# A change to a kernel

A Trainium2 kernel in raw Bass. Each change is traced through the code before it is run; then its result is given, and at the end why.

## The inputs

From the reference program:

~~~python
kernel_name = 'mk_vit_tower_postln_d4_tok_img1024_r4_c03c64'
~~~

The reference program's inputs, by name, type and shape:

~~~text
x: float32 [32, 3, 128, 128]
L0_tok_W: float32 [256, 768]
L0_tok_b: float32 [256]
L0_attn_qkv_w: float32 [768, 256]
L0_attn_q_norm_w: float32 [16]
L0_attn_q_norm_b: float32 [16]
L0_attn_k_norm_w: float32 [16]
L0_attn_k_norm_b: float32 [16]
L0_attn_proj_w: float32 [256, 256]
L0_attn_proj_b: float32 [256]
L0_ffn_norm_scale: float32 [256]
L0_ffn_w_router: float32 [8, 256]
L0_ffn_w_up: float32 [8, 1408, 256]
L0_ffn_w_down: float32 [8, 256, 704]
L1_attn_Wq: float32 [256, 256]
L1_attn_Wk: float32 [256, 256]
L1_attn_Wv: float32 [256, 256]
L1_attn_Wo: float32 [256, 256]
L1_attn_Wbet: float32 [256, 16]
L1_attn_Wf: float32 [256, 16]
L1_attn_norm_w: float32 [256]
L1_ffn_W_r: float32 [256, 256]
L1_ffn_W_k: float32 [256, 256]
L1_ffn_W_v: float32 [256, 256]
L1_ffn_mu_r: float32 [256]
L1_ffn_mu_k: float32 [256]
L2_attn_w_qkv: float32 [768, 256]
L2_attn_w_out: float32 [256, 256]
L2_ffn_controller: float32 [256, 16, 4]
L2_ffn_f1: float32 [256, 16, 4, 64]
L2_ffn_f2: float32 [16, 4, 64, 256]
L2_ffn_bias: float32 [16, 4, 64]
L3_attn_W: float32 [256, 256]
L3_attn_b: float32 [256]
L3_ffn_weight_int8: int8 [256, 256]
L3_ffn_weight_scale: float32 [256, 1]
L3_ffn_bias: float32 [256]
~~~

## The kernel

This version passes the check below. Parts that the changes do not touch are left out, as marked.

~~~python
from contextlib import ExitStack
import concourse.bass as bass
from concourse import mybir
ALU = mybir.AluOpType
ACT = mybir.ActivationFunctionType
AX = mybir.AxisListType
F32 = mybir.dt.float32
BF16 = mybir.dt.bfloat16
I32 = mybir.dt.int32
U32 = mybir.dt.uint32
I8 = mybir.dt.int8
P = 128
D = 256
# ... lines 14 to 16 left out
T = IMAGES * TOK // P
PAIR = 2
TURNS = T // PAIR
HEADS = 16
# ... lines 21 to 26 left out
E = 8
# ... lines 28 to 35 left out
GPT = P // GROUP
# ... lines 37 to 39 left out
    def __init__(self, eng, sem, turn=0, per=0):
        self.eng, self.sem, self.base, self.n = eng, sem, turn * per, 0
# ... lines 42 to 119 left out
def attention_act(act, sem, turn, p, s, B, stage, scale):
# ... lines 121 to 129 left out
    if stage in ("exp_a", "exp_b"):
# ... lines 131 to 133 left out
        for k in range(2):
            r = 2 * half + k
            ins = act.activation(pt[:, r, :, :], B[r].rearrange("p (c n) -> p c n", c=HC), ACT.Exp, scale=scale)
# ... lines 137 to 164 left out
def score_matmuls(pe, S, QT, KT, masks=None):
    if masks is not None:
        for r in range(HR):
            pe.matmul(S[:, r, 0:2 * KEYS], masks[0], masks[1], start=True, stop=False, skip_group_check=True)
    for hf in range(DC):
        for r in range(HR):
            rows = slice(SLOT * r, SLOT * (r + 1))
            for i in range(2):
                at = slice(i * TOK, (i + 1) * TOK)
                ins = pe.matmul(S[at, r, hf * KEYS:(hf + 1) * KEYS], QT[rows, hf, at],
                                KT[rows, hf, i, :, :].rearrange("p e k -> p (e k)"),
                                start=masks is None, stop=True, skip_group_check=True)
# ... lines 177 to 205 left out
def vit_tower(nc, io, out):
    ctx = ExitStack()
    with ctx:
        def sb(name, shape, dt=F32, where=ctx):
            return where.enter_context(nc.sbuf_tensor(name, shape, dt))
        banks = ctx.enter_context(nc.psum_tensor("banks", [P, 8, 512], F32))
        H = sb("H", [P, T, D])
        ident = sb("ident", [P, P])
        ident_bf = sb("ident_bf", [P, P], BF16)
        minus_half = sb("minus_half", [P, 2 * HEADS])
# ... lines 216 to 219 left out
        io["out"] = out
        def first_constants(sp):
            sp.dma_start(ident[:, :], io["ident"]).then_inc(loaded, 16)
            sp.dma_start(ident_bf[:, :], io["ident_bf"]).then_inc(loaded, 16)
        gate = sb("gate", [P, 2, T])
        const = routing_constants(nc, ctx)
        which = sb("which", [P, T, 8], U32)
        scores = sb("scores", [P, 2, T, E])
        scores_all, top = scores[:, 0, :, :], scores[:, 1, :, :]
        def fetch_constants(sp):
            for name in const:
                sp.dma_start(const[name][:], io[name]).then_inc(const_in, 16)
        embed_and_first_attention(nc, io, banks, H, ident, minus_half, loaded, scores_all, top, which, xn_rows, fetch_constants,
                                  first_constants)
        vit_rest(nc, io, banks, H, ident, ident_bf, minus_half, const, const_in, scores_all, top, which, gate, xn_rows,
                 token_rows, scores)
def rsqrt_pool(pool, sem_in, value, ap, half, sem_out):
    pool.wait_ge(sem_in, value)
    pool.tensor_tensor(ap, ap, half, ALU.pow).then_inc(sem_out, 1)
def embed_and_first_attention(nc, io, banks, H, ident, minus_half, loaded, scores_all, top, which, xn_rows, fetch_constants, first_constants):
    with ExitStack() as ctx:
        def sb(name, shape, dt=F32):
            return ctx.enter_context(nc.sbuf_tensor(name, shape, dt))
        sem = Sems(nc, ctx, "a")
# ... lines 244 to 277 left out
        stats = sb("stats", [P, 6])
        agg = sb("agg", [P, 2])
# ... lines 280 to 301 left out
        third = [(b_proj, "proj_b"), (w_proj, "proj_w"), (rms_w, "rms_w"), (w_router, "router_w")]
# ... lines 303 to 307 left out
        with nc.Block() as block:
            @block.sync
            def _(sp):
                def load(t):
                    sp.dma_start(patches[t % SLOTS_IN][:, :, :], io["patches"][t, :, :, :]
                                 ).then_inc(sem(f"patches{t % SLOTS_IN}"), 16)
                for dst, name in first:
                    sp.dma_start(dst[:], io[name]).then_inc(sem("first_weights"), 16)
                load(0)
                first_constants(sp)
                for dst, name in second:
                    sp.dma_start(dst[:], io[name]).then_inc(sem("second_weights"), 16)
                load(1)
                for dst, name in third:
                    sp.dma_start(dst[:], io[name]).then_inc(sem("third_weights"), 16)
# ... lines 323 to 337 left out
            def _(pool):
                pool.wait_ge(sem("third_weights"), 16 * len(third))
                pool.wait_ge(sem("half_set"), 1)
                def residual(t):
# ... lines 342 to 344 left out
                    pool.tensor_tensor(xb[t % 3][:, :], H[:, t, :], b_proj[:, :], ALU.add).then_inc(sem("biased"), 1)
                def ln_rstd(t):
                    pool.wait_ge(sem("ln_var"), t + 1)
                    pool.tensor_tensor(agg[:, 1:2], agg[:, 1:2], minus_half[:, 0:1], ALU.pow).then_inc(sem("ln_rstd"), 1)
                def rms_rstd(t):
                    pool.wait_ge(sem("rms_ready"), t + 1)
                    pool.tensor_tensor(ss[:, :], ss[:, :], minus_half[:, 0:1], ALU.pow).then_inc(sem("rms_rstd"), 1)
                ticks([(0, residual), (2, ln_rstd), (2, rms_rstd)])
            @block.tensor
            def _(pe):
# ... lines 355 to 372 left out
                def turn_h(t):
                    pe.wait_ge(sem("h_made"), t + 1)
                    transposes(pe, halves(HTB), H[:, t, :], ident[:, :], DC).then_inc(sem("hT_made"), 1)
# ... lines 376 to 442 left out
                pe.wait_ge(sem("third_weights"), 16 * len(third))
# ... lines 444 to 456 left out
            def _(act):
# ... lines 458 to 470 left out
                def exponent(t):
                    act.wait_ge(sem("shifted"), t + 1)
                    act.activation(probs[:, :], probs[:, :], ACT.Exp, scale=HD ** -0.5).then_inc(sem("probs"), 1)
                def head_guess(t):
# ... lines 475 to 477 left out
                    act.activation(log_var[:, :], hs[:, :], ACT.Ln, bias=head_eps[:, :], scale=1.0 / HD
                                   ).then_inc(sem("head_log"), 1)
                    act.wait_ge(sem("head_log"), t + 1)
                    act.activation(guess[:, :], log_var[:, :], ACT.Exp, scale=-0.5).then_inc(sem("head_guess"), 1)
# ... lines 482 to 498 left out
                def copy_qk(t):
                    act.wait_ge(sem("qkT_made"), t + 1)
                    act.activation(QT[:, :, :], halves(QKT[:, 0:D]), ACT.Identity, bias=head_w[:, 1:2],
                                   scale=head_w[:, 0:1]).then_inc(sem("qT_copied"), 1)
                    for e in range(2):
                        ins = act.activation(KT[:, :, :, e, :].rearrange("p c i k -> p (c i) k"),
                                             QKT[:, D:2 * D].rearrange("p (c k) -> p c k", k=TOK), ACT.Identity,
                                             bias=k_cols[:, 1, e:e + 1], scale=k_cols[:, 0, e:e + 1])
                    ins.then_inc(sem("kT_copied"), 1)
                def rms(t):
# ... lines 509 to 511 left out
                    act.activation(sq2[:, :], H[:, t, :], ACT.Square, accum_out=ss[:, :]).then_inc(sem("rms_sum"), 1)
# ... lines 513 to 518 left out
            def _(dve):
                def embedded(t):
                    dve.wait_ge(sem("embedded"), t + 1)
                    dve.tensor_tensor(H[:, t, :], X, b_tok[:, :], ALU.add).then_inc(sem("h_made"), 1)
                def add(t):
# ... lines 524 to 527 left out
                    dve.bn_stats(stats[:, :], r[:, :]).then_inc(sem("ln_stats"), 1)
                    dve.wait_ge(sem("ln_stats"), t + 1)
                    dve.bn_aggr(agg[:, :], stats[:, :]).then_inc(sem("ln_agg"), 1)
                    dve.wait_ge(sem("ln_agg"), t + 1)
                    dve.tensor_scalar(agg[:, 1:2], agg[:, 1:2], 1e-5, None, ALU.add).then_inc(sem("ln_var"), 1)
                def shift(t):
# ... lines 534 to 551 left out
                def normed(t):
                    dve.wait_ge(sem("ln_rstd"), t + 1)
                    dve.tensor_scalar(H[:, t, :], r[:, :], agg[:, 0:1], agg[:, 1:2], ALU.subtract, ALU.mult
# ... lines 555 to 585 left out
                def scaled(t):
                    dve.wait_ge(sem("rms_rstd"), t + 1)
                    dve.scalar_tensor_tensor(out=xn_all[:, t, :], in0=H[:, t, :], scalar=ss[:, :], in1=rms_w[:, :],
# ... lines 589 to 604 left out
                dve.memset(minus_half[:, :], -0.5).then_inc(sem("half_set"), 1)
# ... lines 606 to 619 left out
                for c in range(DC):
                    ins = dve.tensor_tensor(heads[:, c, :, :], heads[:, c, :, :], bcast(w_mean[:, c, :], 2, HD),
                                            ALU.subtract)
# ... lines 623 to 627 left out
                dve.wait_ge(sem("third_weights"), 16 * len(third))
                ticks([(0, embedded), (2, add), (1, shift), (0, head_sums), (2, normed), (0, scale_heads), (1, copy_PT),
# ... lines 630 to 635 left out
LOT = PAIRS // 4
ACT_LOT = 3
# ... lines 638 to 640 left out
    def sb(name, shape, dt=F32):
        return ctx.enter_context(nc.sbuf_tensor(name, shape, dt))
# ... lines 643 to 647 left out
def expert_layer(nc, ctx, sem, io, banks, ident, const, const_in, scores_all, top, which, gate, xn_rows, token_rows,
                 early_loads):
    def sb(name, shape, dt=F32):
        return ctx.enter_context(nc.sbuf_tensor(name, shape, dt))
# ... lines 652 to 660 left out
    both = sb("both", [P, T, E], BF16)
# ... lines 662 to 704 left out
    def sync(sp):
        sp.wait_ge(sem("tile_at"), 1)
        for j in range(USED):
# ... lines 708 to 713 left out
            sp.dma_start(w_up[p][:, :, :], io["up_w"][:, bass.ds(e, 1), :, :].rearrange("p e c n -> p (e c) n")
# ... lines 715 to 717 left out
    def gpsimd(pool):
        def fetch_down(j):
# ... lines 720 to 723 left out
            pool.dma_start(w_down[p][:, :, :],
                           io["down_w"][:, bass.ds(e, 1), :, :].rearrange("p e c n -> p (e c) n")
# ... lines 726 to 766 left out
    def tensor(pe):
# ... lines 768 to 825 left out
        m = both[:, :, :].rearrange("p t e -> p (t e)")
# ... lines 827 to 856 left out
    def scalar(act):
# ... lines 858 to 889 left out
        for i in range(LOT):
            ins = act.activation(distance[:, i, :], const["row_no"][:, :], ACT.Square, scale=-1.0,
                                 bias=row[:, ACT_LOT * LOT + i:ACT_LOT * LOT + i + 1])
        ins.then_inc(sem("distance"), 1)
        act.wait_ge(sem("slot_hot"), 1)
        act.activation(named[:, 1, :, :], slot_hot[:, :, :], ACT.Copy, scale=const["lane"][:, 0:1]
                       ).then_inc(sem("lane_named"), 1)
        act.wait_ge(sem("distance"), 1)
        act.activation(row_hot[:, ACT_LOT * LOT:PAIRS, :], distance[:, :, :], ACT.Relu, scale=-1.0, bias=1.0
# ... lines 899 to 912 left out
    def choose_slots(dve, tally):
# ... lines 914 to 920 left out
        dve.tensor_tensor(both[:, :, :], hot[:, 0, :, :], hot[:, 1, :, :], ALU.add).then_inc(sem("both_hot"), 1)
        dve.tensor_tensor(shifted[:, :, :], scores_all[:, :, :], bcast(top[:, :, 0], 2, E), ALU.subtract
                          ).then_inc(sem("scores_shifted"), 1)
        dve.tensor_tensor(gate[:, 1, :], top[:, :, 1], top[:, :, 0], ALU.subtract).then_inc(sem("tops_shifted"), 1)
# ... lines 925 to 934 left out
        tally.mark(dve.tensor_tensor(tiles_before[:, :, :], tiles_before[:, :, :], per_tile[:, :, :], ALU.subtract))
# ... lines 936 to 942 left out
        tally.mark(dve.tensor_tensor(starts[:, :, :], ends[:, :, :], need[:, :, :], ALU.subtract))
# ... lines 944 to 946 left out
        tally.mark(dve.tensor_tensor(odd_first[:, :], starts[:, 0, :], starts[:, 1, :], ALU.subtract))
        tally.mark(dve.scalar_tensor_tensor(out=odds_from[:, :], in0=ends[:, 1, E - 1:E], scalar=2.0, in1=whole[:, :],
                                            op0=ALU.mult, op1=ALU.subtract))
# ... lines 950 to 957 left out
        tally.mark(dve.tensor_tensor(parts[:, 1, :], need[:, 0, :], need[:, 1, :], ALU.subtract))
# ... lines 959 to 961 left out
        tally.mark(dve.scalar_tensor_tensor(out=jump[:, :], in0=odd_at[:, :], scalar=float(TOK), in1=ends_at[:, :],
                                            op0=ALU.mult, op1=ALU.subtract))
# ... lines 964 to 986 left out
    def name_rows(dve, tally):
        tally.mark(dve.tensor_scalar(slot_at[:, :], slot[:, :], WHOLE, WHOLE, ALU.add, ALU.subtract))
        tally.settle()
        tally.mark(dve.scalar_tensor_tensor(out=row[:, :], in0=slot[:, :], scalar=MIDDLE, in1=slot_at[:, :], op0=ALU.add,
                                            op1=ALU.subtract))
# ... lines 992 to 998 left out
        dve.tensor_tensor(row[:, :], row[:, :], upper[:, :], ALU.subtract).then_inc(sem("row"), 1)
# ... lines 1000 to 1070 left out
def vit_rest(nc, io, banks, H, ident, ident_bf, minus_half, const, const_in, scores_all, top, which, gate, xn_rows,
             token_rows, spare):
# ... lines 1073 to 1075 left out
    with ExitStack() as ctx:
        def sb(name, shape, dt=F32):
            return ctx.enter_context(nc.sbuf_tensor(name, shape, dt))
        sem = Sems(nc, ctx, "f")
# ... lines 1080 to 1088 left out
        def fetch_weights(sp):
            for name in weights:
                sp.dma_start(weights[name], io[name]).then_inc(sem("middle_weights"), 16)
# ... lines 1092 to 1113 left out
        with ExitStack() as work:
# ... lines 1115 to 1117 left out
            with ExitStack() as buffers:
                experts = expert_layer(nc, buffers, work_sem, io, banks, ident, const, const_in, scores_all, top, which, gate,
                                       xn_rows, token_rows, lambda sp: [load(sp) for load in loads])
            delta = delta_layer(nc, work_sem, io, banks, H, ident, minus_half, token_rows, gate, chains, rates, front,
# ... lines 1122 to 1154 left out
        def fetch_experts(sp):
            for g in range(EARLY):
                sp.dma_start(f1[g][:, :, :, :], io["f1"][g]).then_inc(f_in[g], 16)
                sp.dma_start(f2[g][:, :, :], io["f2"][g]).then_inc(f_in[g], 16)
# ... lines 1159 to 1161 left out
        middle_layers(nc, io, banks, H, ident, ident_bf, minus_half, keep, perm_t, sel, weights, next_o,
                      [sem(f"o_in{p}") for p in range(SLOTS_IN)], fetch_experts)
        last_layers(nc, io, banks, H, ident, ident_bf, minus_half, sel, perm_t, f1, f2, f_in, inter, res_x, spare)
# ... lines 1165 to 1174 left out
def delta_front_buffers(nc, ctx):
    def sb(name, shape, dt=F32):
        return ctx.enter_context(nc.sbuf_tensor(name, shape, dt))
    ng = IMAGES // CG * TOK
    return {"w": sb("w_delta", [P, DC, 3 * D]), "w_rate": sb("w_rate", [P, DC, 2 * HEADS]), "ys": sb("ys", [P, YS, 2, D]),
            "stats": [sb(f"stats_d{p}", [P, 6]) for p in range(2)], "agg": sb("agg_d", [P, T, 2]),
            "shift": sb("shift_d", [P, T]),
# ... lines 1182 to 1184 left out
    def sb(name, shape, dt=F32):
        return ctx.enter_context(nc.sbuf_tensor(name, shape, dt))
# ... lines 1187 to 1193 left out
def delta_layer(nc, sem, io, banks, H, ident, minus_half, token_rows, gate, chains, rates, front, chain, all_sent,
# ... lines 1195 to 1198 left out
    stats, agg, shift, xT = (front[n] for n in ("stats", "agg", "shift", "xT"))
# ... lines 1200 to 1252 left out
    def early_loads(sp):
        sp.dma_start(w[:, :, :], io["delta_w"]).then_inc(sem("weights"), 16)
        sp.dma_start(w_rate[:, :, :], io["rate_w"]).then_inc(sem("weights"), 16)
# ... lines 1256 to 1308 left out
    def tensor(pe):
        def turn(t):
# ... lines 1311 to 1313 left out
            transposes(pe, turned_bank(t), H[:, t, :], ident[:, :], DC).then_inc(sem("xT_made"), 1)
# ... lines 1315 to 1432 left out
    def scalar(act):
        def norm(t):
            act.wait_ge(sem("ln_shift"), t + 1)
            act.activation(H[:, t, :], H[:, t, :], ACT.Identity, bias=shift[:, t:t + 1],
                           scale=agg[:, t, 1:2]).then_inc(sem("ln_done"), 1)
# ... lines 1438 to 1460 left out
        def rates_of(g):
# ... lines 1462 to 1464 left out
            act.activation(rate_made[:, :], rate_bank(), ACT.Tanh, scale=0.5).then_inc(sem("rate_made"), 1)
# ... lines 1466 to 1473 left out
        def scaled_values(t, dst):
            for g in range(CG):
                ins = act.activation(dst[:, g, :], v[:, g, :, t], ACT.Copy, scale=rn[:, g, t:t + 1])
# ... lines 1477 to 1482 left out
        def fade(t, h):
# ... lines 1484 to 1487 left out
            for g in (2 * h, 2 * h + 1):
                ins = act.activation(S[t % 2][:, g, :, :].rearrange("p v k -> p (v k)"),
                                     S[(t + 1) % 2][:, g, :, :].rearrange("p v k -> p (v k)"), ACT.Copy,
                                     scale=rate[:, g, 1, t:t + 1])
# ... lines 1492 to 1501 left out
        def mean_out():
            act.wait_ge(sem("o_summed"), 1)
            act.activation(n2[:, :, summed_early], o_n2(), ACT.Identity, scale=1.0 / HD, bias=small[:, 0:1]
                           ).then_inc(sem("on_mean"), 1)
        def guess(at, n):
            act.activation(rn[:, :, at], n2[:, :, at], ACT.Ln).then_inc(sem("on_log"), 1)
            act.wait_ge(sem("on_log"), n)
            act.activation(rn[:, :, at], rn[:, :, at], ACT.Exp, scale=-0.5).then_inc(sem("on_guess"), 1)
# ... lines 1510 to 1611 left out
    def vector(dve):
        once = Tally(dve, sem("dve_once"))
        def collect(t):
            p, x = t % 2, H[:, t, :]
# ... lines 1616 to 1622 left out
            dve.bn_stats(stats[p][:, :], x).then_inc(sem("ln_stats"), 1)
            dve.wait_ge(sem("ln_stats"), t + 1)
            dve.bn_aggr(agg[:, t, :], stats[p][:, :]).then_inc(sem("ln_agg"), 1)
            dve.wait_ge(sem("ln_agg"), t + 1)
            dve.tensor_scalar(agg[:, t, 1:2], agg[:, t, 1:2], 0.25e-5, None, ALU.add).then_inc(sem("ln_var"), 1)
# ... lines 1628 to 1729 left out
    def gpsimd(pool):
        def rstd(t):
            pool.wait_ge(sem("ln_var"), t + 1)
            pool.tensor_tensor(agg[:, t, 1:2], agg[:, t, 1:2], minus_half[:, 0:1], ALU.pow
                               ).then_inc(sem("ln_rstd"), 1)
            pool.wait_ge(sem("ln_rstd"), t + 1)
            pool.tensor_scalar(shift[:, t:t + 1], agg[:, t, 0:1], agg[:, t, 1:2], -1.0, ALU.mult, ALU.mult
# ... lines 1737 to 1829 left out
def middle_layers(nc, io, banks, H, ident, ident_bf, minus_half, keep, perm_t, sel, weights, next_o, o_in, fetch_more):
    with ExitStack() as ctx:
        def sb(name, shape, dt=F32):
            return ctx.enter_context(nc.sbuf_tensor(name, shape, dt))
        sem = Sems(nc, ctx, "b")
# ... lines 1835 to 1838 left out
        r1, r2, r3 = (sb(f"r{n}", [P, D]) for n in (1, 2, 3))
        stats = [sb(f"stats_b{n}", [P, 6]) for n in range(3)]
        agg = [sb(f"agg_b{n}", [P, 2]) for n in range(3)]
# ... lines 1842 to 1886 left out
        with nc.Block() as block:
# ... lines 1888 to 1895 left out
            def _(pool):
                def difference(t):
# ... lines 1898 to 1902 left out
                    pool.tensor_tensor(diff[:, :, :, :].rearrange("p c i t -> p (c i) t"), now, old, ALU.subtract
# ... lines 1904 to 1909 left out
                def rstd(n):
                    def step(t):
                        pool.wait_ge(sem(f"ln{n}_var"), t + 1)
                        pool.tensor_tensor(agg[n][:, 1:2], agg[n][:, 1:2], minus_half[:, 0:1], ALU.pow
                                           ).then_inc(sem(f"ln{n}_rstd"), 1)
# ... lines 1915 to 1917 left out
            def _(pe):
# ... lines 1919 to 1947 left out
                def turn_x3(t):
# ... lines 1949 to 1953 left out
                    transposes(pe, halves(X3T), H[:, t, :], ident[:, :], DC).then_inc(sem("x3T_made"), 1)
# ... lines 1955 to 1959 left out
                def select(t):
# ... lines 1961 to 1965 left out
                    for c in range(DC):
                        for k in range(2):
                            rows = slice(k * TOK, (k + 1) * TOK)
                            ins = pe.matmul(banks[:, 2 + k, c * D:(c + 1) * D], H[rows, t, c * P:(c + 1) * P],
# ... lines 1970 to 2031 left out
            def _(act):
# ... lines 2033 to 2043 left out
                def gates(t):
# ... lines 2045 to 2049 left out
                    act.activation(gate[:, :], R, ACT.Tanh, scale=0.5).then_inc(sem("r_gate"), 1)
# ... lines 2051 to 2055 left out
                def exponent(t):
                    act.wait_ge(sem("shifted"), t + 1)
                    act.activation(probs[:, :], probs[:, :], ACT.Exp, scale=HD ** -0.5).then_inc(sem("probs"), 1)
# ... lines 2059 to 2070 left out
                def copy_qk(t):
# ... lines 2072 to 2075 left out
                    for e in range(2):
                        ins = act.activation(KT[:, :, :, e, :].rearrange("p c i k -> p (c i) k"),
                                             QKT[:, D:2 * D].rearrange("p (c k) -> p c k", k=TOK), ACT.Copy,
                                             scale=parity[:, e:e + 1])
# ... lines 2080 to 2098 left out
            def _(dve):
                def statistics(n, r, t):
                    dve.wait_ge(sem(f"added{n}"), t + 1)
                    dve.bn_stats(stats[n][:, :], r[:, :]).then_inc(sem(f"ln{n}_stats"), 1)
                    dve.wait_ge(sem(f"ln{n}_stats"), t + 1)
                    dve.bn_aggr(agg[n][:, :], stats[n][:, :]).then_inc(sem(f"ln{n}_agg"), 1)
                    dve.wait_ge(sem(f"ln{n}_agg"), t + 1)
                    dve.tensor_scalar(agg[n][:, 1:2], agg[n][:, 1:2], 1e-5, None, ALU.add
                                      ).then_inc(sem(f"ln{n}_var"), 1)
                def normed(n, dst, r, t):
                    dve.wait_ge(sem(f"ln{n}_rstd"), t + 1)
                    dve.tensor_scalar(dst, r[:, :], agg[n][:, 0:1], agg[n][:, 1:2], ALU.subtract, ALU.mult
                                      ).then_inc(sem(f"ln{n}_done"), 1)
                def add_out(t):
                    dve.wait_ge(sem("projected"), t + 1)
                    dve.tensor_tensor(r3[:, :], OUTP, x2[t % 3][:, :], ALU.add).then_inc(sem("added2"), 1)
                    statistics(2, r3, t)
# ... lines 2116 to 2125 left out
                def shift(t):
# ... lines 2127 to 2134 left out
                def normed_out(t):
                    normed(2, H[:, t, :], r3, t)
                def add_delta(t):
# ... lines 2138 to 2140 left out
                    dve.tensor_tensor(r1[:, :], OP, H[:, t, :], ALU.add).then_inc(sem("added0"), 1)
                    statistics(0, r1, t)
# ... lines 2143 to 2158 left out
                def normed_delta(t):
                    normed(0, x1[t % 2][:, :], r1, t)
                def add_mixed(t):
# ... lines 2162 to 2165 left out
                    dve.wait_ge(sem("gated"), t + 1)
                    dve.scalar_tensor_tensor(out=r2[:, :], in0=gated[:, :], scalar=0.5, in1=x1[t % 2][:, :],
                                             op0=ALU.mult, op1=ALU.add).then_inc(sem("added1"), 1)
                    statistics(1, r2, t)
                def divide(t):
                    dve.wait_ge(sem("o_made"), t + 1)
                    dve.reciprocal(den[:, :], out_view(O)[:, :, HD]).then_inc(sem("den"), 1)
                    dve.wait_ge(sem("den"), t + 1)
                    if t:
                        dve.wait_ge(sem("oT_made"), t)
                    dve.tensor_tensor(per_head(o[:, :]), out_view(O)[:, :, 0:HD], bcast(den[:, :], 2, HD), ALU.mult
                                      ).then_inc(sem("o_divided"), 1)
                def spread_perm(t):
                    dve.wait_ge(sem("perm_turned"), t + 1)
                    if t >= 2:
                        dve.wait_ge(sem("selected"), t - 1)
                    dve.tensor_tensor(spread[t % 2][:, :, :], bcast(PERM[:, 0:ME], 1, 4), bcast(in_quad[:, :], 2, ME),
                                      ALU.mult).then_inc(sem("spread"), 1)
                def normed_mixed(t):
                    if t >= 3:
                        dve.wait_ge(sem("added2"), t - 2)
                    normed(1, x2[t % 3][:, :], r2, t)
                ticks([(4, add_out), (1, mix), (4, normed_out), (3, shift), (0, add_delta), (4, permutation),
                       (3, copy_PT), (0, normed_delta), (1, add_mixed), (3, divide), (4, spread_perm),
                       (1, normed_mixed)])
def last_layers(nc, io, banks, H, ident, ident_bf, minus_half, sel, perm_t, f1, f2, f_in, inter, res, spare):
    with ExitStack() as ctx:
        def sb(name, shape, dt=F32):
            return ctx.enter_context(nc.sbuf_tensor(name, shape, dt))
        sem = Sems(nc, ctx, "z")
        mote_bias = sb("mote_bias", [P, ME // 2])
        own = sb("own", [P, P])
        inner = [sb(f"inner{p}", [P, 2, T * GPT]) for p in range(2)]
        w_lam = sb("w_lam", [P, DC, D])
        b_lam = sb("b_lam", [P, DC])
        back = [sb(f"back{p}", [P, GPT // 2, D]) for p in range(BACKS)]
        r1 = [sb(f"r1_e{p}", [P, D]) for p in range(2)]
        r2 = [sb(f"r2_e{p}", [P, D]) for p in range(2)]
        x = [sb(f"x_e{p}", [P, D]) for p in range(4)]
        xT = [sb(f"xT_e{p}", [P, DC, 2, TOK + 1]) for p in range(2)]
# ... lines 2206 to 2212 stand in the diff
        scale = sb("scale_q", [P, 1])
        inv = sb("inv_q", [P, 1])
        w8 = sb("w8", [P, DC, D // 4], I32)
# ... lines 2216 to 2226 stand in the diff
        def stored_before(q):
            return 16 * (q // 3)
        def flat(ap):
            return ap.rearrange("p c n -> p (c n)")
        def mixed_bank(t):
            return banks[:, t % 2, 0:D]
        def turned_bank(t):
            return banks[:, 2 + t % 2, 0:D]
        def lam_bank(t):
            return banks[:, 4 + t % 2, 0:D]
        def scanned_bank(t):
            return banks[:, 6 + t % 2, 0:D]
        def q_bank(t):
            return banks[:, t % 2, 0:D]
        def segments(ap):
            return ap.rearrange("p c i t -> p (c i) t")
        def spread(ap):
            return ap.rearrange("p (s t) -> p s t", t=TOK)
        def halves(ap):
            return ap.rearrange("p (c n) -> p c n", c=DC)
        def ticks(steps, last):
            for tick in range(T + last):
                for lag, step in steps:
                    if 0 <= tick - lag < T:
                        step(tick - lag)
        with nc.Block() as block:
            @block.sync
            def _(sp):
                sp.dma_start(mote_bias[:], io["mote_bias"]).then_inc(sem("mote_bias"), 16)
                sp.dma_start(own[:], io["own_tok"]).then_inc(sem("own"), 16)
                for g in range(EARLY, 4):
                    sp.dma_start(f1[g][:, :, :, :], io["f1"][g]).then_inc(f_in[g], 16)
                    sp.dma_start(f2[g][:, :, :], io["f2"][g]).then_inc(f_in[g], 16)
                for dst, name in weights:
                    sp.dma_start(dst[:], io[name]).then_inc(sem("weights"), 16)
                def first_back(quads):
                    for p in range(3):
                        sp.wait_ge(sem(f"stored{p}"), 16 * len(range(p, quads.stop, 3)))
                    at = slice(4 * quads.start, 4 * quads.stop)
                    for g in range(2):
                        sp.dma_start(back[0][g * ME + at.start:g * ME + at.stop, :, :], inter[0:GPT, at, :]
                                     .rearrange("(k g) e d -> g e k d", g=2)[g]).then_inc(sem("back0"), 16)
                for q in range(QUADS):
                    sp.wait_ge(sem("res_low"), q + 1)
                    sp.wait_ge(sem("res_high"), q + 1)
                    sp.dma_start(inter[:, 4 * q:4 * q + 4, :], res[q % 3][:, :, :]).then_inc(sem(f"stored{q % 3}"), 16)
                    if q == QUADS - 3:
                        first_back(range(0, SPLIT))
                first_back(range(SPLIT, QUADS))
                for t in range(1, T):
                    if t >= BACKS:
                        sp.wait_ge(sem("mixed_back"), t - BACKS + 1)
                    sp.dma_start(back[t % BACKS][:, :, :], inter[t * GPT:(t + 1) * GPT, :, :]
# ... lines 2280 to 2286 stand in the diff
            def _(pe):
                def hidden(q):
                    if q % 4 == 0:
                        pe.wait_ge(f_in[q // 4], 32)
                    if q >= 2:
                        pe.wait_ge(sem("inner"), q - 1)
                    for j in range(2):
                        for c in range(DC):
                            for h in range(2):
                                e = 4 * q + 2 * j + h
                                ins = pe.matmul(banks[h * FE:(h + 1) * FE, q % 2, j * P:(j + 1) * P],
                                                f1[q // 4][:, e % 16, c, :], sel[:, c, e, :], start=(c == 0),
                                                stop=(c == 1), skip_group_check=True)
                    ins.then_inc(sem("inner_sums"), 1)
                def expert_out(q):
                    pe.wait_ge(sem("inner"), q + 1)
                    if q >= 3:
                        pe.wait_ge(sem("res_low"), q - 2)
                        pe.wait_ge(sem("res_high"), q - 2)
                    for j in range(2):
                        for h in range(2):
                            rows = slice(h * FE, (h + 1) * FE)
                            ins = pe.matmul(banks[:, 2 + 2 * (q % 3) + h, j * D:(j + 1) * D], inner[q % 2][rows, j, :],
                                            f2[q // 4][rows, 2 * (q % 4) + j, :], start=True, stop=True,
                                            skip_group_check=True)
                    ins.then_inc(sem("expert_out"), 1)
                def mix_back(t):
                    pe.wait_ge(sem(f"back{t % BACKS}"), 16 * (t // BACKS) + (64 if t % BACKS == 0 else 16))
                    pe.wait_ge(sem("owned"), t + 1)
                    if t >= 2:
                        pe.wait_ge(sem("ln1_done"), t - 1)
                    pe.matmul(mixed_bank(t), ident[:, :], H[:, t, :], start=True, stop=False, skip_group_check=True)
                    for k in range(GPT // 2):
                        at = slice(k * 2 * GROUP, (k + 1) * 2 * GROUP)
                        ins = pe.matmul(mixed_bank(t)[at, :], perm_t[:, t, at], back[t % BACKS][:, k, :], start=False,
                                        stop=True, skip_group_check=True, tile_position=(0, k * 2 * GROUP))
                    ins.then_inc(sem("mixed_back"), 1)
                def turn_x(t):
                    pe.wait_ge(sem("ln1_done"), t + 1)
                    if t >= 2:
                        pe.wait_ge(sem("xT_copied"), t - 1)
                    transposes(pe, halves(turned_bank(t)), x[t % 4], ident[:, :], DC).then_inc(sem("xT_made"), 1)
# ... lines 2329 to 2337 left out
                def turn_y(t):
# ... lines 2339 to 2341 left out
                    for c in range(DC):
                        for i in range(2):
                            ins = pe.matmul(scanned_bank(t)[i * TOK:(i + 1) * TOK, c * P:(c + 1) * P],
# ... lines 2345 to 2347 left out
                def turn_q(t):
# ... lines 2349 to 2351 left out
                    transposes(pe, halves(q_bank(t)), qf[t % 2], ident[:, :], DC).then_inc(sem("qT_made"), 1)
# ... lines 2353 to 2361 left out
                def turn_v(t):
                    pe.wait_ge(sem("dequantized"), t + 1)
                    if t >= 2:
                        pe.wait_ge(sem("added3"), t - 1)
                    transposes(pe, halves(scanned_bank(t)), vT[t % 2].rearrange("p c n -> p (c n)"), ident[:, :], DC
# ... lines 2367 to 2384 left out
            def _(act):
                def relu(q):
# ... lines 2387 to 2389 left out
                    for j in range(2):
                        ins = act.activation(inner[q % 2][:, j, :], banks[:, q % 2, j * P:(j + 1) * P], ACT.Relu,
                                             bias=mote_bias[:, 2 * q + j:2 * q + j + 1])
# ... lines 2393 to 2398 left out
                             banks[:, 3 + 2 * (q % 3), :].rearrange("p (j d) -> p j d", j=2)
                             ).then_inc(sem("res_high"), 1)
                def normed(n, dst, r, t):
                    act.wait_ge(sem(f"ln{n}_shift"), t + 1)
                    act.activation(dst, r, ACT.Identity, bias=shift[n][t % 2][:, :],
                                   scale=agg[n][t % 2][:, 1:2]).then_inc(sem(f"ln{n}_done"), 1)
                def first_norm(t):
                    if t >= 4:
                        act.wait_ge(sem("added2"), t - 3)
                    normed(1, x[t % 4][:, :], mixed_bank(t), t)
                def copy_xT(t):
                    act.wait_ge(sem("xT_made"), t + 1)
                    if t >= 2:
                        act.wait_ge(sem("stepped"), t - 1)
                        act.wait_ge(sem("lam_logits"), t - 1)
                    act.copy(segments(xT[t % 2])[:, :, 1:TOK + 1], spread(turned_bank(t))).then_inc(sem("xT_copied"), 1)
                def gate(t):
                    act.wait_ge(sem("lam_logits"), t + 1)
                    if t >= 2:
                        act.wait_ge(sem("scanned"), t - 1)
                    for m in range(DC):
                        ins = act.activation(lam[t % 2][:, m, :, 1:TOK + 1], spread(lam_bank(t)[:, m * P:(m + 1) * P]),
                                             ACT.Sigmoid, bias=b_lam[:, m:m + 1])
                    ins.then_inc(sem("lam"), 1)
                def second_norm(t):
                    normed(2, H[:, t, :], r2[t % 2][:, :], t)
                def copy_qT(t):
                    act.wait_ge(sem("unmagic_set"), 1)
                    act.wait_ge(sem("qT_made"), t + 1)
                    if t >= 2:
                        act.wait_ge(sem("int_sums"), t - 1)
                    act.activation(flat(qT[t % 2]), q_bank(t), ACT.Identity, bias=unmagic[:, 0:1]
                                   ).then_inc(sem("qT_copied"), 1)
                def dequantize(t):
                    act.wait_ge(sem("int_sums"), t + 1)
                    if t >= 2:
                        act.wait_ge(sem("v_turned"), t - 1)
                    for m in range(DC):
                        ins = act.activation(vT[t % 2][:, m, :], lam_bank(t)[:, m * P:(m + 1) * P], ACT.Identity,
                                             bias=bias[:, m:m + 1], scale=w_scale[:, m:m + 1])
                    ins.then_inc(sem("dequantized"), 1)
# ... lines 2440 to 2449 stand in the diff
                    if q + 1 < QUADS:
                        relu(q + 1)
                    copy_high(q)
                act.preload_act_table_set("sigmoid_and_others")
                act.wait_ge(sem("weights"), 16 * len(weights))
                act.copy(w[:, :, :], w8[:, :, :].bitcast(I8)).then_inc(sem("w_ready"), 1)
                ticks([(1, first_norm), (2, gate), (1, copy_xT), (5, second_norm)], 5)
                act.wait_ge(sem("scaled"), 1)
# ... lines 2458 to 2471 stand in the diff
                                           ALU.mult, ALU.mult).then_inc(sem(f"ln{n}_shift"), 1)
                    return step
                def steps_of_x(t):
                    pool.wait_ge(sem("xT_copied"), t + 1)
                    if t >= 2:
                        pool.wait_ge(sem("y_turned"), t - 1)
                    x_now = segments(xT[t % 2])
# ... lines 2479 to 2495 stand in the diff
                pool.wait_ge(sem("own"), 16)
                for t in range(T):
                    pool.tensor_tensor(perm_t[:, t, :], perm_t[:, t, :], own[:, :], ALU.mult).then_inc(sem("owned"), 1)
                ticks([(0, rstd(1)), (1, steps_of_x), (4, rstd(2))], 4)
                ticks([(0, third_norm)], 0)
            @block.vector
            def _(dve):
                def copy_low(q):
                    dve.wait_ge(sem("expert_out"), q + 1)
                    if q >= 3:
                        dve.wait_ge(sem(f"stored{q % 3}"), stored_before(q))
# ... lines 2507 to 2519 stand in the diff
                def add_scanned(t):
                    dve.wait_ge(sem("y_turned"), t + 1)
                    if t >= 2:
                        dve.wait_ge(sem("ln2_done"), t - 1)
                    dve.scalar_tensor_tensor(out=r2[t % 2][:, :], in0=x[t % 4][:, :], scalar=2.0, in1=scanned_bank(t),
                                             op0=ALU.mult, op1=ALU.add).then_inc(sem("added2"), 1)
                    dve.wait_ge(sem("added2"), t + 1)
                    statistics(2, r2[t % 2][:, :], t)
                def scan(t):
                    dve.wait_ge(sem("lam"), t + 1)
                    dve.wait_ge(sem("stepped"), t + 1)
                    if t < 2:
                        dve.wait_ge(sem("padded"), 6)
                    line = y[t % 2][:, :, :, :].rearrange("p c i t -> p (c i t)")
                    dve.tensor_tensor_scan(line, line, lam[t % 2][:, :, :, :].rearrange("p c i t -> p (c i t)"), 0.0,
                                           ALU.add, ALU.mult).then_inc(sem("scanned"), 1)
                def row_largest(t):
                    dve.wait_ge(sem("ln2_done"), t + 1)
                    dve.tensor_reduce(largest[:, t:t + 1], H[:, t, :], AX.X, ALU.max, apply_absolute_value=True
                                      ).then_inc(sem("largest"), 1)
                def quantize(t):
                    if t >= 2:
                        dve.wait_ge(sem("qT_made"), t - 1)
                    dve.tensor_scalar(qf[t % 2][:, :], H[:, t, :], inv[:, 0:1], MAGIC, ALU.mult, ALU.add
# ... lines 2544 to 2554 stand in the diff
                dve.memset(unmagic[:, :], -MAGIC).then_inc(sem("unmagic_set"), 1)
                dve.wait_ge(sem("largest"), T)
                dve.tensor_reduce(top[:, :], largest[:, :], AX.X, ALU.max).then_inc(sem("row_top"), 1)
                dve.wait_ge(sem("tops"), 1)
                dve.tensor_reduce(scale[:, :], banks[:, 2, 0:P], AX.X, ALU.max).then_inc(sem("largest_of_all"), 1)
                dve.wait_ge(sem("largest_of_all"), 1)
                dve.tensor_scalar(scale[:, :], scale[:, :], 1.0 / 127.0, 1e-5, ALU.mult, ALU.max
                                  ).then_inc(sem("scale"), 1)
                dve.wait_ge(sem("scale"), 1)
                dve.reciprocal(inv[:, :], scale[:, :]).then_inc(sem("inv"), 1)
                dve.wait_ge(sem("weights"), 16 * len(weights))
                dve.tensor_scalar(w_scale[:, :], w_scale[:, :], scale[:, 0:1], None, ALU.mult
                                  ).then_inc(sem("scaled"), 1)
                dve.wait_ge(sem("inv"), 1)
                ticks([(0, quantize), (3, add_int)], 3)
BACKS = 3
def one_ahead(step):
    def next_step(t):
        if t + 1 < T:
            step(t + 1)
    return next_step
def laid_out_more(inputs, a, rows, wide, tok):
    import numpy as np
    val, gate = np.split(a("L0_ffn_w_up"), 2, axis=1)
    full = (HIDC - 1) * P
    up = np.concatenate([gate[:, 0:full], val[:, full:], gate[:, full:], val[:, full - P:full], val[:, 0:full - P]], 1)
    up = up.transpose(2, 0, 1).reshape(DC, P, E, 2 * HID).transpose(1, 2, 0, 3)
    down = np.pad(a("L0_ffn_w_down").transpose(2, 0, 1), ((0, HIDC * P - HID), (0, 0), (0, 0)))
    down = down.reshape(HIDC, P, E, D).transpose(1, 2, 0, 3)
    def line(v):
        return np.broadcast_to(np.asarray(v, np.float32)[None, :], (P, len(v)))
    def columns(v):
        return v.reshape(DC, P).T
    order = [8 * hf + 2 * r + e for e in range(2) for r in range(HR) for hf in range(DC)]
    by_parity = np.concatenate([np.arange(HD) + HD * h for h in order])
    order = [8 * hf + 2 * r + e for r in range(HR) for hf in range(DC) for e in range(2)]
    by_chunk = np.concatenate([np.arange(HD) + HD * h for h in order])
    qkv = a("L0_attn_qkv_w").T
    qkv = np.concatenate([qkv[:, 0:2 * D], qkv[:, 2 * D:][:, by_parity]], 1)
    lanes = np.stack([np.tile(a("L0_attn_" + n), P // HD) for n in ("q_norm_w", "q_norm_b", "k_norm_w", "k_norm_b")], 1)
# ... lines 2595 to 2681 left out
def kernel(**inputs):
# ... lines 2683 to 2686 left out
    io = {n: nc.dram_tensor("in_" + n, a.shape, mybir.dt.from_np(a.dtype), kind="ExternalInput").ap()
          for n, a in arrays.items()}
    out = nc.dram_tensor("out", (IMAGES * TOK, D), F32, kind="ExternalOutput").ap()
    vit_tower(nc, io, out)
    r = launch(nc, [{"in_" + n: a for n, a in arrays.items()}], core_ids=[0])
    return r.results[0]["out"].reshape(IMAGES, TOK, D)
~~~

## The check

Each version is built for the chip and then run in the instruction-level simulator with its race detector on. The run must end, and the outputs must be finite and agree with the reference within bounds. A version can fail by a data race, a semaphore race, a deadlock, NaN or inf, wrong values, a read of memory that it has not written, or a refusal by the build. The simulator fills memory that was never written with NaN and refuses most reads of bytes that still belong to an earlier tile.

## Change 1, to the kernel above

~~~diff
--- before.py
+++ after.py
@@ -2206,7 +2206,8 @@
         lam = [sb(f"lam{p}", [P, DC, 2, TOK + 1]) for p in range(2)]
         y = [sb(f"y{p}", [P, DC, 2, TOK + 1]) for p in range(2)]
         stats = {n: [sb(f"stats_{n}{p}", [P, 6]) for p in range(2)] for n in (1, 2, 3)}
-        agg = {n: [sb(f"agg_{n}{p}", [P, 2]) for p in range(2)] for n in (1, 2, 3)}
+        agg = {n: [sb(f"agg_{n}{p}", [P, 2]) for p in range(2)] for n in (1, 2)}
+        agg3 = [sb(f"agg_3{p}", [P, 2]) for p in range(4)]
         shift = {n: [sb(f"shift_{n}{p}", [P, 1]) for p in range(2)] for n in (1, 2, 3)}
         largest = sb("largest", [P, T])
         top = sb("top_q", [P, 1])
@@ -2216,11 +2217,11 @@
         w = sb("w_int", [P, DC, D], BF16)
         w_scale = sb("w_scale", [P, DC])
         bias = sb("bias_q", [P, DC])
-        qf, r3 = r1, r2
+        qf, r3 = r1, [r2[0][:, :], r2[1][:, :], back[0][:, 0, :], back[0][:, 1, :]]
         vT = [b[:, :, :, :].rearrange("p c i t -> p (c i t)")[:, 0:D].rearrange("p (c n) -> p c n", c=DC) for b in xT]
         unmagic = sb("unmagic", [P, 1])
         qT = [sb(f"qT_q{p}", [P, DC, P], BF16) for p in range(2)]
-        res_q = [sb("res_q0", [P, D]), spare[:, :, :, :].rearrange("p n t e -> p (n t e)")]
+        res_q = x
         QUADS = ME // 4
         weights = [(w_lam, "lam_w"), (b_lam, "lam_b"), (w8, "int8_w"), (w_scale, "int8_scale"), (bias, "int8_b")]
         SPLIT = 12
@@ -2280,7 +2281,7 @@
                                  .rearrange("(k g) e d -> (g e) k d", g=2)).then_inc(sem(f"back{t % BACKS}"), 16)
                 for t in range(T):
                     sp.wait_ge(sem(f"third{t % 2}"), t // 2 + 1)
-                    sp.dma_start(io["out"][t * P:(t + 1) * P, :], res_q[t % 2][:, :]).then_inc(sem(f"out{t % 2}"), 16)
+                    sp.dma_start(io["out"][t * P:(t + 1) * P, :], res_q[t % 4][:, :]).then_inc(sem(f"out{t % 2}"), 16)
                 for p in range(2):
                     sp.wait_ge(sem(f"out{p}"), 16 * (T // 2))
             @block.tensor
@@ -2440,10 +2441,10 @@
                 def odd_third_norm(t):
                     if t % 2:
                         act.wait_ge(sem("ln3_shift"), t // 2 + 1)
-                        if t >= 3:
-                            act.wait_ge(sem("out1"), 16 * (t // 2))
-                        act.activation(res_q[1], r3[1][:, :], ACT.Identity, bias=shift[3][1][:, :],
-                                       scale=agg[3][1][:, 1:2]).then_inc(sem("third1"), 1)
+                        if t >= 5:
+                            act.wait_ge(sem("out1"), 16 * (t // 2 - 1))
+                        act.activation(res_q[t % 4][:, :], r3[t % 4], ACT.Identity, bias=shift[3][1][:, :],
+                                       scale=agg3[t % 4][:, 1:2]).then_inc(sem("third1"), 1)
                 act.wait_ge(sem("mote_bias"), 16)
                 relu(0)
                 for q in range(QUADS):
@@ -2458,14 +2459,13 @@
                 ticks([(0, copy_qT), (1, dequantize), (3, odd_third_norm)], 3)
             @block.gpsimd
             def _(pool):
-                def root(n, t):
+                def root(n, t, var):
                     pool.wait_ge(sem(f"ln{n}_var"), t + 1)
-                    pool.tensor_tensor(agg[n][t % 2][:, 1:2], agg[n][t % 2][:, 1:2], minus_half[:, 0:1], ALU.pow
-                                       ).then_inc(sem(f"ln{n}_rstd"), 1)
+                    pool.tensor_tensor(var, var, minus_half[:, 0:1], ALU.pow).then_inc(sem(f"ln{n}_rstd"), 1)
                     pool.wait_ge(sem(f"ln{n}_rstd"), t + 1)
                 def rstd(n):
                     def step(t):
-                        root(n, t)
+                        root(n, t, agg[n][t % 2][:, 1:2])
                         if t >= 2:
                             pool.wait_ge(sem(f"ln{n}_done"), t - 1)
                         pool.tensor_scalar(shift[n][t % 2][:, :], agg[n][t % 2][:, 0:1], agg[n][t % 2][:, 1:2], -1.0,
@@ -2479,17 +2479,18 @@
                     pool.tensor_tensor(segments(y[t % 2])[:, :, 1:TOK + 1], x_now[:, :, 0:TOK], x_now[:, :, 1:TOK + 1],
                                        ALU.subtract).then_inc(sem("stepped"), 1)
                 def third_norm(t):
-                    root(3, t)
+                    mean, std = agg3[t % 4][:, 0:1], agg3[t % 4][:, 1:2]
+                    root(3, t, std)
                     if t % 2:
                         if t >= 3:
                             pool.wait_ge(sem("third1"), t // 2)
-                        pool.tensor_scalar(shift[3][1][:, :], agg[3][1][:, 0:1], agg[3][1][:, 1:2], -1.0,
-                                           ALU.mult, ALU.mult).then_inc(sem("ln3_shift"), 1)
+                        pool.tensor_scalar(shift[3][1][:, :], mean, std, -1.0, ALU.mult, ALU.mult
+                                           ).then_inc(sem("ln3_shift"), 1)
                         return
-                    if t >= 2:
-                        pool.wait_ge(sem("out0"), 16 * (t // 2))
-                    pool.tensor_scalar(res_q[t % 2][:, :], r3[t % 2][:, :], agg[3][t % 2][:, 0:1],
-                                       agg[3][t % 2][:, 1:2], ALU.subtract, ALU.mult).then_inc(sem("third0"), 1)
+                    if t >= 4:
+                        pool.wait_ge(sem("out0"), 16 * (t // 2 - 1))
+                    pool.tensor_scalar(res_q[t % 4][:, :], r3[t % 4], mean, std, ALU.subtract, ALU.mult
+                                       ).then_inc(sem("third0"), 1)
                 for b in (*xT, *lam, *y):
                     pool.memset(segments(b)[:, :, 0], 0.0).then_inc(sem("padded"), 1)
                 pool.wait_ge(sem("padded"), 6)
@@ -2507,13 +2508,13 @@
                     dve.tensor_copy(res[q % 3].rearrange("p (j h) d -> p j h d", h=2)[:, :, 0, :],
                                     banks[:, 2 + 2 * (q % 3), :].rearrange("p (j d) -> p j d", j=2)
                                     ).then_inc(sem("res_low"), 1)
-                def statistics(n, r, t):
+                def statistics(n, r, t, both=None):
+                    both = agg[n][t % 2] if both is None else both
                     dve.bn_stats(stats[n][t % 2][:, :], r).then_inc(sem(f"ln{n}_stats"), 1)
                     dve.wait_ge(sem(f"ln{n}_stats"), t + 1)
-                    dve.bn_aggr(agg[n][t % 2][:, :], stats[n][t % 2][:, :]).then_inc(sem(f"ln{n}_agg"), 1)
+                    dve.bn_aggr(both[:, :], stats[n][t % 2][:, :]).then_inc(sem(f"ln{n}_agg"), 1)
                     dve.wait_ge(sem(f"ln{n}_agg"), t + 1)
-                    dve.tensor_scalar(agg[n][t % 2][:, 1:2], agg[n][t % 2][:, 1:2], 1e-5, None, ALU.add
-                                      ).then_inc(sem(f"ln{n}_var"), 1)
+                    dve.tensor_scalar(both[:, 1:2], both[:, 1:2], 1e-5, None, ALU.add).then_inc(sem(f"ln{n}_var"), 1)
                 def add_back(t):
                     dve.wait_ge(sem("mixed_back"), t + 1)
                     statistics(1, mixed_bank(t), t)
@@ -2544,11 +2545,11 @@
                                       ).then_inc(sem("q_ready"), 1)
                 def add_int(t):
                     dve.wait_ge(sem("v_turned"), t + 1)
-                    if t >= 2:
-                        dve.wait_ge(sem(f"third{t % 2}"), t // 2)
-                    dve.tensor_tensor(r3[t % 2][:, :], scanned_bank(t), H[:, t, :], ALU.add).then_inc(sem("added3"), 1)
+                    if t >= 4:
+                        dve.wait_ge(sem(f"third{t % 2}"), t // 2 - 1)
+                    dve.tensor_tensor(r3[t % 4], scanned_bank(t), H[:, t, :], ALU.add).then_inc(sem("added3"), 1)
                     dve.wait_ge(sem("added3"), t + 1)
-                    statistics(3, r3[t % 2][:, :], t)
+                    statistics(3, r3[t % 4], t, agg3[t % 4])
                 for q in range(QUADS):
                     copy_low(q)
                 ticks([(6, row_largest), (0, add_back), (3, scan), (4, add_scanned)], 6)
~~~

### Trace

1. The diff, in order:
 - `agg` loses key 3. `agg3` gives four [P,2] tiles.
 - `r3` grows to four APs: `r2[0]`, `r2[1]`, `back[0][:,0,:]` and `back[0][:,1,:]`. `res_q` becomes the four `x` buffers, and `spare` and `res_q0` drop out.
 - The SP store reads `res_q[t % 4]`; its semaphore stays `out{t % 2}`.
 - ACT `odd_third_norm` waits on `out1` from t=5 for 16*(t//2-1), and uses `x[t%4]`, `r3[t%4]` and `agg3[t%4]`.
 - Pool `root` takes the variance AP. `third_norm` waits on `out0` from t=4 for 16*(t//2-1).
 - DVE `statistics` takes an optional aggregate. `add_int` waits on `third{t%2}` from t=4 for t//2-1.

2. Shapes. The old `spare` view had 2*T*E elements and served as a D=256 row with E=8, so T=16. `inner` of width T*GPT takes `banks[.., ..P]`, which gives GPT=8 and GPT//2=4. `back[0][:,1,:]` therefore exists and is [P,256] fp32. Each `x` is [P,D]. All new operands of Pool lie in SBUF. Space shrinks by the 1 KiB of `res_q0` and grows by a few bytes. No remaining printed line uses `agg[3]`: `normed` and `rstd` run with n of 1 and 2.

3. Is `back[0]` still being read or filled when `add_int(2)` writes `back[0][:,0,:]`? Its last PE reader is `mix_back(15)`, since 15 % 3 = 0. PE waits there for `back0` at 16*5+64 = 144, which is every transfer into that slot (four of the first loads, then t=3,6,9,12,15). DVE `add_back(15)` waits for `mixed_back` 16. `add_int` comes later on DVE, so load and read are both behind it.

4. Are `r2[0]` and `r2[1]` free at `add_int(0)` and `add_int(1)`? ACT `second_norm` reads them. `row_largest(15)` on DVE waits for `ln2_done` 16, and DVE waits for `largest` before going on. Free.

5. Are the `x` buffers free when the third norm writes them? Readers are PE `turn_x` and DVE `add_scanned`; the writer is ACT `first_norm`. Pool's write at t=0 follows `ln3_var` 1, hence `added3` 1, hence `v_turned` 1, which PE gives after its `turn_x` work. DVE's `add_scanned(15)` signalled `added2`, DVE waited for it, and it precedes these DVE instructions. ACT at t=1 writes `x[1]` after `ln3_shift` 1 from Pool, which follows `ln3_var` 2. The first-use handover holds.

6. Reuse of `r3` and `agg3`. At t=4 DVE waits for `third0` at 1, which Pool posts on the instruction reading `r3[0]` and `agg3[0]` for tile 0. At t=5 it waits for `third1` at 1, ACT's read of tile 1; Pool's own read of `agg3[1]` precedes `ln3_shift`, on which ACT waited. At t=9, `third1` 3 covers tiles 1, 3, 5. At t=15, `third1` 6 covers up to tile 11, the previous user of slot 3. Counts agree. `stats[3][t%2]` is ordered on DVE by the `ln3_agg` wait. `shift[3][1]` has one buffer, and Pool waits for `third1` at t//2: at t=3 for 1, tile 1's read. Closed.

7. Reads before writes: `agg3[k]` is filled by `bn_aggr` before the add and the pow, and `root` waits for `ln3_var`. DVE is ahead of Pool by at most four tiles, and no cycle appears: SP stores depend only on `third0` and `third1`, whose producers wait on stores of four tiles earlier.

8. Reuse of `res_q`. Slot 0 is used by t=0, 4, 8, 12. Pool at t=4 has `pool.wait_ge(sem("out0"), 16)`. `out0` receives 16 from each of the stores of t=0, 2, 4 and so on. By count, 16 is one store; is it certainly that of tile 0? The SP lines are `sp.wait_ge(sem(f"third{t % 2}"), t // 2 + 1)` and then `sp.dma_start(...).then_inc(sem(f"out{t % 2}"), 16)`, with no wait on `out0` between them. Formerly Pool waited for `out0` 16 at t=2 before making tile 2, so only one store on `out0` was ever outstanding. Now Pool's t=2 has no such wait: it posts `third0` 2 as soon as tile 2 is ready, and SP issues store 2 once `third1` 1 has let store 1 go.

9. At Pool's t=4, stores 0 and 2 can therefore both be in flight on `out0`. The Trainium skill's DMA page states that each of up to 16 engines posts its own +1, that two DMAs in flight sharing one semaphore can fill each other's count, and that completion is not FIFO per issuing engine. Twelve increments of store 0 plus four of store 2 meet the wait for 16. Can another chain order store 0 before store 2? DVE waits only on `third0` and `third1`; PE and ACT, through t=3, wait on no `out` semaphore. Nothing does.

10. Middle trip: t=8 waits for `out0` 48, needing stores 0, 2, 4; store 6 may be in flight too, so its increments count as well. Last: t=14 waits for 96, with stores up to 12 issued. ACT's side is the same: at t=5 `out1` 16 can be met by stores 1 and 3 together. The final SP waits for 16*8 = 128 need every store, so they are sound.

11. Consequence in memory: Pool's write of `x[0]` at t=4 may overlap the DMA read of `x[0]` for tile 0, a data race that follows from the ambiguous wait. The values would usually still be right if the stores land in order. The primary fault is the wait itself, which increments of different DMAs can satisfy; it is present in the program's ordering whatever the timing.

12. Weighing: buffer handover, shapes and the `third` counts hold. Four result slots are tracked by two semaphores with two stores allowed outstanding on each. The forecast is a semaphore race on `out0`, first at Pool's t=4, with the data race on `x[0]` as its companion.

Verdict before the run: it fails with a semaphore race (chance of passing: 10 in 100).

### Result

The version failed with a semaphore race.

~~~text
SemaphoreRace: Pool (I-17100) waits for semaphore $129 z_out0 >= 16, which can be met by SP (I-15412) (incremented it to 16) and also by SP (I-15416) (incremented it to 32): on hardware the wait may pass after either.
~~~

## Trying a fix

Steps 8 to 10 found this fault. Pool (I-17100) waits for `z_out0` >= 16; SP (I-15412) raises it to 16 and SP (I-15416) to 32, the stores of tiles 0 and 2. Each of four slots needs its own semaphore, on `out1`'s side as well, keeping the added depth.

~~~diff
--- before.py
+++ after.py
@@ -2282,7 +2282,7 @@
                 for t in range(T):
                     sp.wait_ge(sem(f"third{t % 2}"), t // 2 + 1)
-                    sp.dma_start(io["out"][t * P:(t + 1) * P, :], res_q[t % 4][:, :]).then_inc(sem(f"out{t % 2}"), 16)
-                for p in range(2):
-                    sp.wait_ge(sem(f"out{p}"), 16 * (T // 2))
+                    sp.dma_start(io["out"][t * P:(t + 1) * P, :], res_q[t % 4][:, :]).then_inc(sem(f"out{t % 4}"), 16)
+                for p in range(4):
+                    sp.wait_ge(sem(f"out{p}"), 16 * (T // 4))
             @block.tensor
             def _(pe):
@@ -2443,5 +2443,5 @@
                         act.wait_ge(sem("ln3_shift"), t // 2 + 1)
                         if t >= 5:
-                            act.wait_ge(sem("out1"), 16 * (t // 2 - 1))
+                            act.wait_ge(sem(f"out{t % 4}"), 16 * (t // 4))
                         act.activation(res_q[t % 4][:, :], r3[t % 4], ACT.Identity, bias=shift[3][1][:, :],
                                        scale=agg3[t % 4][:, 1:2]).then_inc(sem("third1"), 1)
@@ -2489,5 +2489,5 @@
                         return
                     if t >= 4:
-                        pool.wait_ge(sem("out0"), 16 * (t // 2 - 1))
+                        pool.wait_ge(sem(f"out{t % 4}"), 16 * (t // 4))
                     pool.tensor_scalar(res_q[t % 4][:, :], r3[t % 4], mean, std, ALU.subtract, ALU.mult
                                        ).then_inc(sem("third0"), 1)
~~~

With `out{t % 4}`, a store's predecessor on its semaphore is the store of tile t - 4, whose full count Pool or ACT awaits before posting tile t. No two stores share a semaphore in flight. Tiles 4 to 7 wait for 16, tiles 12 to 15 for 48, and SP ends with 64 on each. The risks are two more semaphores, a name clash in left-out lines, and a hidden hazard on the borrowed `x` or `back[0]`; the trace's handover steps make that last one unlikely. Chance of passing: 88 in 100.

The patched version passed the check.

The pass confirms that the semaphore race is gone and that no second fault lay behind it in the simulator; the patched version was not run on a chip. It is a cure: each store semaphore has at most one store outstanding, and the four result slots stay. It gives up no overlap, only two more semaphores. ACT's side was patched in the same run, so no run shows that hunk's need alone.

## Why change 1 failed

The Trainium skill's DMA page gives the rule: a DMA's engines post their increments separately, so two DMAs in flight on one semaphore can fill each other's count. Before the change, Pool's wait at tile 2 and ACT's at tile 3 held back the next post until the previous store had landed. A chip could be harmed too: Pool could overwrite `x[0]` while engines still read it (not run).

The trace in hindsight. The forecast was right. Steps 8 and 9 decided it, and they hold: Pool's wait for 16 at t=4, two stores on `out0`, and no chain that orders them. Recounted, 48 at t=8, 96 at t=14, 16 on `out1` at t=5 and 128 at the end are correct. The companion overlap on `x[0]` in step 11 follows from the same loose wait; the message reports only the semaphore race. The patched version does not have the overlap, since each slot waits on its own store semaphore. Its pass also leaves the handover of `r2`, `back[0]`, `x` and `agg3` in steps 3 to 7 unchallenged in the simulator.

To carry over. When a ring of DMA store buffers is deepened and its reuse waits are relaxed, count how many stores may be in flight on each completion semaphore. A wait for an intermediate count needs each later increment ordered behind it, or behind the increments that it counted, as one semaphore per buffer slot gives here.
